# A change to a kernel

A Trainium2 kernel in raw Bass for eight cores. Each change is traced through the code before it is run; then its result is given, and at the end why.

## The inputs

From the reference program:

~~~python
kernel_name = 'mk_macaron_d2_jaxref_r4_f19e78'
~~~

The reference program's inputs, by name, type and shape, before any split over the cores:

~~~text
L0_attn_x: float32 [2, 2048, 256]
L0_attn_q_w: float32 [256, 256]
L0_attn_k_w: float32 [256, 256]
L0_attn_v_w: float32 [256, 256]
L0_attn_Wq: float32 [16, 16, 16]
L0_attn_Wk: float32 [16, 16, 16]
L0_attn_g_w: float32 [256, 256]
L0_attn_g_b: float32 [256]
L0_attn_base_decay_logits: float32 [16, 16]
L0_attn_out_w: float32 [256, 256]
L0_attn_out_b: float32 [256]
L0_attn_ln_g: float32 [256]
L0_attn_ln_b: float32 [256]
L0_ffn_Win: float32 [256, 64]
L0_ffn_bin_: float32 [64]
L0_ffn_W1: float32 [64, 16]
L0_ffn_b1: float32 [64, 16]
L0_ffn_W2: float32 [64, 16]
L0_ffn_b2: float32 [64]
L0_ffn_Wout: float32 [64, 256]
L0_ffn_bout: float32 [256]
L1_attn_Wq: float32 [256, 256]
L1_attn_Wk: float32 [256, 256]
L1_attn_Wv: float32 [256, 256]
L1_attn_Wo: float32 [256, 256]
L1_attn_bo: float32 [256]
L1_ffn_wqkv: float32 [2, 256, 1536]
L1_ffn_q_scale: float32 [2, 64]
L1_ffn_k_scale: float32 [2, 64]
L1_ffn_wo: float32 [2, 512, 256]
L1_ffn_ln_g: float32 [2, 256]
L1_ffn_ln_b: float32 [2, 256]
L1_ffn_w1: float32 [2, 256, 1364]
L1_ffn_b1: float32 [2, 1364]
L1_ffn_w2: float32 [2, 682, 256]
L1_ffn_b2: float32 [2, 256]
~~~

## The kernel

This version passes the check below. Parts that the changes do not touch are left out, as marked.

~~~python
from contextlib import ExitStack
import numpy as np
import concourse.bass as bass
from concourse import mybir
ACT = mybir.ActivationFunctionType
ALU = mybir.AluOpType
AX_X = mybir.AxisListType.X
F32 = mybir.dt.float32
BF16 = mybir.dt.bfloat16
F32R = mybir.dt.float32r
I32 = mybir.dt.int32
P = 128
NCORES = 8
BATCHES = 2
B, T, D = 1, 2048, 256
NT = B * T // P
WT = T // P
# ... lines 18 to 20 left out
NG = NT // G
EPS = 1e-5
QT = 6
QN = QT * P
# ... lines 25 to 30 left out
def pipeline(units, unroll, stages, each_step=None):
    def program(eng):
        last_lag = max(lag for lag, _ in stages)
        for n in range(units + last_lag):
            for lag, stage in stages:
                if 0 <= n - lag < units:
                    stage(n - lag, (n - lag) % unroll)
            if each_step:
                each_step(n)
    return program
def after_first(n):
    return n > 0
def wait_reuse(eng, sem, unit, depth, per=1):
    if unit >= depth:
        eng.wait_ge(sem, (unit - (depth - 1)) * per)
def wait_apart(eng, *waits):
    for sem, count in waits:
        if count > 0:
            eng.wait_ge(sem, count)
# ... lines 50 to 62 left out
    def __init__(self, sb, name, g=G):
# ... lines 64 to 69 left out
    def __init__(self, S, name="ln"):
        self.parts, self.mean_var, self.var_eps, self.rstd = (
            S(f"{name}_{x}") for x in ("parts", "mean_var", "var_eps", "rstd"))
def ln_stats(nc, dve, b, s, x, n, p):
    for j in range(b.g):
        at = (n * b.g + j) * D
        nc.vector.bn_stats(b.parts[:, p, j, :], x[:, at:at + D]).then_inc(s.parts, 1)
# ... lines 77 to 85 left out
def ln_apply(nc, dve, b, s, x, z, n, p, z_ready, slot=None):
    dve.wait_ge(s.rstd, n + 1)
    for j in range(b.g):
        at = (n * b.g + j) * D
        nc.vector.tensor_scalar(z[:, p if slot is None else slot, j, :], x[:, at:at + D], b.mean_var[:, p, j, 0:1],
                                b.rstd[:, p, j:j + 1], ALU.subtract, ALU.mult).then_inc(z_ready, 1)
class KanWeights:
    NF, MT = 64, 8
    LOADS = 6
    def __init__(self, nc, c, c_early, w):
        sb = lambda name, shape, dt=F32: c.enter_context(nc.sbuf_tensor("kan_" + name, shape, dt))
        sb_early = lambda name, shape: c_early.enter_context(nc.sbuf_tensor("kan_" + name, shape, F32))
        NF, MT = self.NF, self.MT
# ... lines 99 to 108 left out
    def load(self, eng, loaded):
        for to, src in self.copies:
            eng.dma_start(to, src).then_inc(loaded, 16)
def token_wise_kan(nc, x, ident, kan, consts, arrived=None, loaded=None, W=None, inner=None, prefetch=None):
    NF, MT = kan.NF, kan.MT
    with ExitStack() as c:
        sb = lambda name, shape, dt=F32: c.enter_context(nc.sbuf_tensor(f"ff{Sems.phases}_{name}", shape, dt))
        ps = lambda name, n: c.enter_context(nc.psum_tensor(f"ff{Sems.phases}_{name}", [P, n, 512], F32))
# ... lines 117 to 129 left out
        ps_t, ps_s, ps_b, ps_g, ps_o = ps("kan_pt", KD), ps("kan_ps", 1), ps("kan_pb", 2), ps("kan_pg", 1), ps("kan_po", 2)
        S = Sems(nc)
# ... lines 132 to 134 left out
        s_done, s_ready, split_a, split_ready = S("s_done"), S("s_ready"), S("split_a"), S("split_ready")
        spread_done, relu_done, g_halves, g_ready = S("spread_done"), S("relu_done"), S("g_done"), S("g_ready")
        out_done, x_done = S("out_done"), S("x_done")
        load = W.attention(S, 0, NG) if W else NoLoad()
# ... lines 139 to 142 left out
        with nc.Block() as block:
# ... lines 144 to 200 left out
            def _(act):
# ... lines 202 to 205 left out
                def turned(n, p):
                    wait_reuse(act, s_done, n, 2)
# ... lines 208 to 210 left out
                def s_out(n, p):
                    act.wait_ge(s_done, n + 1)
                    wait_reuse(act, split_ready, n, 2, 2)
                    nc.scalar.activation(s32[:, p, :], ps_s[:, 0, :], ACT.Identity, bias=b_in).then_inc(s_ready, 1)
                def relus(first, last):
                    def stage(n, p):
                        for j in range(first, last):
# ... lines 218 to 220 left out
                            nc.scalar.activation(h[:, j, :], ps_b[:, j % 2, :], ACT.Relu, bias=b1c[:, j:j + 1],
                                                 scale=w1c[:, j:j + 1]).then_inc(relu_done, 1)
# ... lines 223 to 226 left out
            def _(pe):
# ... lines 228 to 237 left out
                def project(n, p):
# ... lines 239 to 244 left out
                    last.then_inc(s_done, 1)
# ... lines 246 to 285 left out
class MemoryWeights:
    LOADS, SEL_LOADS = 8, 1
    def __init__(self, nc, c, w):
        sb = lambda name, shape, dt=F32: c.enter_context(nc.sbuf_tensor("mem_" + name, shape, dt))
# ... lines 290 to 303 left out
    def load(self, eng, loaded, sel_loaded):
        for to, src in self.copies:
            eng.dma_start(to, src).then_inc(loaded, 16)
        eng.dma_start(*self.sel_copy).then_inc(sel_loaded, 16)
def decay_memory(nc, x, ident, consts, w, loaded, sel_loaded):
    DH = 16
    with ExitStack() as c:
        sb = lambda name, shape, dt=F32: c.enter_context(nc.sbuf_tensor("mem_" + name, shape, dt))
# ... lines 312 to 316 left out
        with ExitStack() as c2:
            sb2 = lambda name, shape, dt=F32: c2.enter_context(nc.sbuf_tensor("mem_" + name, shape, dt))
            ps = lambda name, n: c2.enter_context(nc.psum_tensor("mem_" + name, [P, n, 512], F32))
# ... lines 320 to 336 left out
            with nc.Block() as block:
                @block.sync
                def _(sp):
                    def load_rope(n, p):
                        wait_reuse(sp, roped, n, 2, 8)
                        at = n % (NG // B)
                        sp.dma_start(rope[:, p, :, :], w.rope[:, :, ds(at * GT, GT)]).then_inc(rope_in[p], 16)
# ... lines 344 to 357 left out
                def _(act):
# ... lines 359 to 377 left out
                    def cast_sel(n, p):
                        if n == 0:
                            act.wait_ge(sel_loaded, 16)
                        some = slice(4 * n, 4 * n + 4)
                        nc.scalar.activation(w.sel[:, some, :], w.sel_f[:, some, :], ACT.Identity).then_inc(sel_cast, 1)
# ... lines 383 to 436 left out
                def _(pe):
# ... lines 438 to 477 left out
                    order = []
# ... lines 479 to 491 left out
def memory_scan(nc, q_r, k_g, v_p, decay, w):
    NC = T // GT
    UN = 4 * NC
    with ExitStack() as c:
        sb = lambda name, shape, dt=F32: c.enter_context(nc.sbuf_tensor("scan_" + name, shape, dt))
        ps = lambda name, n: c.enter_context(nc.psum_tensor("scan_" + name, [P, n, 512], F32))
# ... lines 498 to 502 left out
        S = Sems(nc)
# ... lines 504 to 582 left out
def memory_out(nc, x, consts, y, z, w):
    g, BANKS = 2, 4
    ng = NT // g
    with ExitStack() as c:
        sb = lambda name, shape, dt=F32: c.enter_context(nc.sbuf_tensor("mo_" + name, shape, dt))
# ... lines 588 to 590 left out
        ps_o = c.enter_context(nc.psum_tensor("mo_po", [P, BANKS, g * D], F32))
        S = Sems(nc)
        out_done, h_done, t2_done, x_done = (S(name) for name in ("out_done", "h_done", "t2_done", "x_done"))
        s = LnSems(S)
        with nc.Block() as block:
# ... lines 596 to 599 left out
            def _(pe):
                def out(n, p):
                    wait_reuse(pe, h_done, n, BANKS)
                    for j in range(g):
                        for hf in range(2):
                            at = hf * B * T + (n * g + j) * P
# ... lines 606 to 610 left out
            def _(dve):
# ... lines 612 to 625 left out
                def scale(n, p):
# ... lines 627 to 643 left out
MT = 6
# ... lines 645 to 649 left out
        self.size = size
        self.before = [sum(size[:n]) for n in range(len(size) + 1)]
# ... lines 652 to 670 left out
class LateNorm:
# ... lines 672 to 678 left out
    def sides(self, n, j):
        tile = self.groups.before[n] + j
        at = tile_at(self.first + tile)
        return self.inner[:, at:at + P], self.late[:, tile * P:(tile + 1) * P]
    def stats(self, dve, n, p):
        nc, groups = self.nc, self.groups
        dve.wait_ge(self.shifted[n], 32 * groups.size[n])
# ... lines 686 to 691 left out
    def scale(self, pool, n, p):
        ln_scale(self.nc, pool, self.ln, self.s, self.consts, n, p, self.groups.before[n + 1], self.groups.size[n])
class EnterInner:
# ... lines 695 to 706 left out
    def scale(self, pool, n, p):
# ... lines 708 to 716 left out
    def apply(self, act, n, p):
        act.wait_ge(self.shift_ready, n + 1)
        for j in range(self.g):
            at = tile_at(n * self.g + j)
# ... lines 721 to 724 left out
    own, before = n % 3, (n - 1) % 3
    return min(own, before), max(own, before), 2 if n == 0 else 0 if own < before else 1
class WeightLoad:
    COLS, RING = 512, 3
    def __init__(self, nc, S, stage, tag, matrices, steps):
        self.nc, self.stage, self.pieces = nc, stage, []
# ... lines 731 to 740 left out
    def issue(self, sp, n):
        for i, r, _, _, src in self.of_step(n):
            wait_reuse(sp, self.low_ready, i, self.RING)
            sp.dma_start(self.stage[:, r, :], src).then_inc(self.arrived[r], 16)
    def high(self, act, n):
        for i, r, high, _, _ in self.of_step(n):
            act.wait_ge(self.arrived[r], i // self.RING * 16 + 16)
# ... lines 748 to 757 left out
        self.stage = c.enter_context(nc.sbuf_tensor("lw_stage", [P, WeightLoad.RING, WeightLoad.COLS], F32))
# ... lines 759 to 770 left out
def window_attention(nc, inner, ident, consts, w, W, layer, masks, first, nt, skip, late, shifted, groups, norm):
    L_TURN, L_PROJ, L_QK, L_ATT, L_LATE = 0, 1, 2, 3, 4
# ... lines 773 to 775 left out
    with ExitStack() as c:
        sb = lambda name, shape, dt=F32: c.enter_context(nc.sbuf_tensor(tag + name, shape, dt))
# ... lines 778 to 801 left out
        ps = lambda name: c.enter_context(nc.psum_tensor(tag + name, [P, 512], F32))
        ps_qk = [ps("ps_q"), ps("ps_k")]
        ps_s = [ps("ps_s0"), ps("ps_s1")]
# ... lines 805 to 807 left out
        S = Sems(nc)
        load = W.mlp(S, layer, nt - 1)
        table_arrived = [S(f"table_in{i}") for i in range(3)]
        loaded, cleared, table_ready = S("loaded"), S("cleared"), S("table_ready")
# ... lines 812 to 817 left out
        s_done, max_done, nmx_ready, exp_done = S("s_done"), S("max_done"), S("nmx_ready"), S("exp_done")
        rsum_ready, p_turned, pT_ready = S("rsum_ready"), S("p_turned"), S("pT_ready")
        p_ready = [S("p_ready_first"), S("p_ready_second")]
        pv_done, oT_high, oT_low, wo_done, inner_done = (
# ... lines 822 to 828 left out
        with nc.Block() as block:
# ... lines 830 to 856 left out
            def _(pool):
                for part in hT:
                    nc.gpsimd.memset(part[:, 0, 1, 0:1].bitcast(F32), 0.0).then_inc(cleared, 1)
                for part in kT:
                    nc.gpsimd.memset(part[:, :, 2, :].bitcast(F32), 0.0).then_inc(cleared, 1)
                nc.gpsimd.memset(v[:, 3, :], 0.0).then_inc(cleared, 1)
# ... lines 863 to 885 left out
            def _(act):
# ... lines 887 to 894 left out
                def copy_v(n, u):
                    act.wait_ge(v_done, n + 1)
                    wait_reuse(act, pv_done, n - skip, 3, 4)
# ... lines 898 to 904 left out
                def turned_qk(n, u):
                    if n == 0:
                        act.wait_ge(cleared, 5)
                    wait_reuse(act, s_done, n - skip, 1, 2)
# ... lines 909 to 913 left out
                def exps(half):
                    def stage(n, u):
                        act.wait_ge(nmx_ready, (n - skip) * 2 + half + 1)
                        for hd in range(4 * half, 4 * half + 4):
                            nc.scalar.activation(pr[:, hd, :], pr[:, hd, :], ACT.Exp,
                                                 bias=nmx[:, u % 2, hd:hd + 1],
                                                 accum_out=sums[:, u % 2, hd:hd + 1]).then_inc(exp_done, 1)
                    return stage
                def normalise_first(n, u):
                    act.wait_ge(rsum_ready, (n - skip) * 2 + 1)
                    for hd in range(4):
                        nc.scalar.activation(pr[:, hd, :], pr[:, hd, :], ACT.Identity,
                                             scale=rsum[:, u % 2, hd:hd + 1]).then_inc(p_ready[0], 1)
                def p_out(*js):
                    def stage(n, u):
                        for j in js:
                            act.wait_ge(p_turned, (n - skip) * 4 + j + 1)
                            wait_reuse(act, pv_done, (n - skip) * 4 + j, 2)
# ... lines 932 to 934 left out
                def o_high(n, u):
                    act.wait_ge(pv_done, (n - skip) * 4 + 4)
# ... lines 937 to 944 left out
            def _(dve):
# ... lines 946 to 972 left out
                def sum_squares(n, u):
# ... lines 974 to 976 left out
                    nc.vector.reduce_sum(ss[:, u % 2, :], squares[:, :, :].rearrange("p i (h d) -> p (i h) d", h=HL),
                                         AX_X).then_inc(ss_done, 1)
# ... lines 979 to 992 left out
                def mask_max(half):
                    def stage(n, u):
# ... lines 995 to 997 left out
                        dve.wait_ge(s_done, (n - skip) * 2 + half + 1)
                        if n > skip:
                            dve.wait_ge(p_turned, (n - skip - 1) * 4 + 2 * half + 2)
                        for hd in range(4 * half, 4 * half + 4):
                            nc.vector.tensor_tensor_reduce(
                                out=pr[:, hd, :], in0=ps_s[hd % 2][:, hd // 2 % 2 * 256:hd // 2 % 2 * 256 + 256],
                                in1=mask[:, which, :], scale=1.0, scalar=-3.4e38, op0=ALU.add, op1=ALU.max,
                                accum_out=mx[:, u % 2, hd:hd + 1]).then_inc(max_done, 1)
                        dve.wait_ge(max_done, (n - skip) * 8 + 4 * half + 4)
                        some = slice(4 * half, 4 * half + 4)
# ... lines 1008 to 1010 left out
                def invert_sums(half):
                    def stage(n, u):
                        some = slice(4 * half, 4 * half + 4)
                        dve.wait_ge(exp_done, (n - skip) * 8 + 4 * half + 4)
                        nc.vector.reciprocal(rsum[:, u % 2, some], sums[:, u % 2, some]).then_inc(rsum_ready, 1)
                    return stage
                def normalise_second(n, u):
                    dve.wait_ge(rsum_ready, (n - skip) * 2 + 2)
                    for hd in range(4, 8):
                        nc.vector.tensor_scalar(pr[:, hd, :], pr[:, hd, :], rsum[:, u % 2, hd:hd + 1], None,
                                                ALU.mult).then_inc(p_ready[1], 1)
# ... lines 1022 to 1032 left out
            def _(pe):
                def turn_h(n, u):
                    if n > L_LATE + skip:
                        pe.wait_ge(inner_done, n - skip - L_LATE)
# ... lines 1037 to 1042 left out
                def project(i, out, done):
                    def stage(n, u):
                        if i == 0:
                            if n == 0:
                                pe.wait_ge(cleared, 2)
# ... lines 1048 to 1051 left out
                        if i == 2:
                            pe.wait_ge(hT_low, min(n + 2, nt) * 2)
                            wait_reuse(pe, inner_done, n - skip, L_LATE - L_PROJ + 1)
# ... lines 1055 to 1058 left out
                def turn_qk(n, u):
                    pe.wait_ge(qk_ready, n + 1)
                    wait_reuse(pe, qk_low, n, 1, 2)
                    wait_reuse(pe, max_done, n - skip, 1, 8)
# ... lines 1063 to 1067 left out
                def scores(half):
                    def stage(n, u):
                        if half == 0:
                            if n == skip:
                                pe.wait_ge(cleared, 5)
                            pe.wait_ge(qk_low, n * 2 + 2)
                        else:
                            pe.wait_ge(max_done, (n - skip) * 8 + 4)
                        low, high, _ = key_slots(n)
                        for j in range(2 * half, 2 * half + 2):
                            for e in range(2):
                                rows = slice(DL * e, DL * e + DL)
                                at = j % 2 * 256
                                last = add_products(nc, ps_s[e][:, at:at + 256].rearrange("p (s t) -> p s t", s=2), [
                                    (qT[a][rows, j, :], kT[b][rows, j, low:high + 1:high - low, :]) for a, b in PARTS_OF])
                        last.then_inc(s_done, 1)
                    return stage
                def turn_p(*js):
                    def stage(n, u):
                        for j in js:
                            pe.wait_ge(p_ready[j // 2], (n - skip) * 4 + j % 2 * 2 + 2)
# ... lines 1089 to 1091 left out
                            for e in range(2):
                                for slot in range(2):
                                    at = (2 * e + slot) * P
# ... lines 1095 to 1098 left out
                def weigh(*js):
                    def stage(n, u):
                        if js[0] == 0:
                            pe.wait_ge(v_ready, n + 1)
                            wait_reuse(pe, oT_low, n - skip, 1)
                        low, high, _ = key_slots(n)
                        windows = (n, n) if n == 0 else (n, n - 1) if n % 3 == low else (n - 1, n)
                        for j in js:
                            pe.wait_ge(pT_ready, (n - skip) * 4 + j + 1)
                            for slot in range(2):
                                vs = windows[slot] % 4 if n or slot == 0 else 3
                                for e in range(2):
                                    hd = 2 * j + e
                                    last = nc.tensor.matmul(ps_o[DL * e:DL * e + DL, j * P:(j + 1) * P],
                                                            v[:, vs, hd * DL:(hd + 1) * DL], pT[:, j % 2, 2 * e + slot, :],
                                                            start=(slot == 0), stop=(slot == 1))
                            last.then_inc(pv_done, 1)
                    return stage
# ... lines 1117 to 1133 left out
        last = nc.tensor.matmul(out, lhs, rhs, start=(i == 0), stop=(i == len(pairs) - 1))
    return last
def gated_mlp(nc, inner, ident, consts, w, W, layer, following, first, groups, late, norm, finish):
# ... lines 1137 to 1141 left out
    RING = MT + MT // 2
    tag = f"gm{Sems.phases}_"
    with ExitStack() as c:
        sb = lambda name, shape, dt=F32: c.enter_context(nc.sbuf_tensor(tag + name, shape, dt))
        ps = lambda name, n: c.enter_context(nc.psum_tensor(tag + "ps_" + name, [P, n, 512], F32))
# ... lines 1147 to 1157 left out
        S = Sems(nc)
        cols_in = S("cols_in")
        load = W.attention(S, following, ng + 1) if following is not None else NoLoad()
# ... lines 1161 to 1167 left out
        at = lambda n, j: tile_at(first + groups.before[n] + j)
        with nc.Block() as block:
# ... lines 1170 to 1247 left out
            def _(act):
# ... lines 1249 to 1260 left out
                def gelus(first, last):
                    def stage(n, p):
                        for m in range(first, last + 1):
# ... lines 1264 to 1272 left out
                            if m > first:
                                act.wait_ge(u_ready, n * MT + m)
                                if n * MT + m - 1 >= RING:
                                    act.wait_ge(out_done, groups.halves_before[(n * MT + m - 1 - RING) // MT + 1])
# ... lines 1277 to 1282 left out
            def _(pe):
                def turn(n, p):
                    wait_reuse(pe, zT_ready, n, 1, KD)
                    pe.wait_ge(z_ready, 2 * groups.before[n + 1])
                    turn_group(nc, ps_t, z, ident, p, groups.size[n]).then_inc(z_turned, 1)
                def hidden(first, last):
                    def stage(n, p):
                        pe.wait_ge(z_low, n * KD + KD)
                        for m in range(first, last):
                            both = ((1, ps_g, g_done, gelu_ready), (0, ps_a, a_done, u_ready))
                            for which, out, done, read in both if m < MT - 1 else both[:1]:
# ... lines 1294 to 1297 left out
                                at = (which * MT + m) * P
# ... lines 1299 to 1314 left out
HF, DF = 16, 16
NU = B * HF
CUTS = 2
PAIR_ROWS = ((0, 2), (1, 1))
DEPTH_S = DF * sum(many for _, many in PAIR_ROWS)
UPPER = P // 2
class FullWeights:
    def __init__(self, nc, c):
        self.wo = c.enter_context(nc.sbuf_tensor("full_wo", [P, KD, D], F32))
        self.bo = c.enter_context(nc.sbuf_tensor("full_bo", [P, D], F32))
def attention_inputs(nc, x, x_own, ident, consts, w, q_parts, k_parts, v_all, x_dram, x_stored, own, full, wo_in):
    rows_own, rows_dram = own
    tiles = [G] * NG + [QG] * (QT // QG)
    units = len(tiles)
    before = [sum(tiles[:u]) for u in range(units + 1)]
# ... lines 1330 to 1332 left out
    PAIRS = NT // 2
    with ExitStack() as c:
        sb = lambda name, shape, dt=F32: c.enter_context(nc.sbuf_tensor("ai_" + name, shape, dt))
        ps = lambda name, n: c.enter_context(nc.psum_tensor("ai_ps_" + name, [P, n, 512], F32))
# ... lines 1337 to 1342 left out
        S = Sems(nc)
# ... lines 1344 to 1352 left out
        with nc.Block() as block:
            @block.sync
            def _(sp):
# ... lines 1356 to 1359 left out
                def store(u, p):
                    to, at = (k_parts, first_col(u)) if is_key(u) else (q_parts, first_col(u) - T)
                    for m in range(2):
                        sp.wait_ge(low_ready, u * 2 + m + 1)
                        for part in range(CUTS):
                            sp.dma_start(to[8 * m:8 * m + 8, part, :, at:at + width(u)],
                                         parts[:, p, m, part, 0:width(u)].bitcast(F32)).then_inc(stored[p][m], 16)
                pipeline(units, 2, [(0, store)])(sp)
# ... lines 1368 to 1371 left out
            def _(pool):
                def scale(u, p):
                    ln_scale(nc, pool, ln, s, consts, u, p, before[u + 1], tiles[u])
                def gather(u, p):
# ... lines 1376 to 1378 left out
                    for t in range(2 * u, min(2 * u + 2, QT)):
# ... lines 1380 to 1382 left out
                pipeline(units, 2, [(0, scale), (0, gather)])(pool)
            @block.scalar
            def _(act):
# ... lines 1386 to 1397 left out
                def v_out(pair):
                    to_v = v_all[:, :].rearrange("p (h t d) -> p t h d", h=HF, t=WT)
                    act.wait_ge(v_done, pair + 1)
                    for j in range(2):
                        nc.scalar.activation(to_v[:, 2 * pair + j, :, :],
                                             ps_v[:, pair % 2, j * D:(j + 1) * D].rearrange("p (h d) -> p h d", h=HF),
                                             ACT.Identity).then_inc(v_ready, 1)
                pipeline(units, 2, [(1, turned), (2, tops), (2, early_pair(v_out))])(act)
                for pair in range(EARLY, PAIRS):
                    v_out(pair)
            @block.vector
            def _(dve):
                def statistics(u, p):
                    if u == NG:
                        dve.wait_ge(gathered, 16 * QT)
# ... lines 1413 to 1423 left out
                def cut(u, p):
                    for m in range(2):
                        at = u * 2 + m
                        dve.wait_ge(top_ready, at + 1)
                        top, low = (parts[:, p, m, i, 0:width(u)] for i in range(CUTS))
                        nc.vector.tensor_tensor(low, ps_q[:, 2 * p + m, 0:width(u)], top,
                                                ALU.subtract).then_inc(low_ready, 1)
                pipeline(units, 2, [(1, normalise), (0, statistics), (3, cut)])(dve)
            @block.tensor
            def _(pe):
# ... lines 1434 to 1445 left out
                            last = nc.tensor.matmul(ps_q[:, 2 * p + m, 0:width(u)],
                                                    wp[:, k, 1 if is_key(u) else 0, m * P:(m + 1) * P],
                                                    zT[:, k, first_col(u):first_col(u) + width(u)],
                                                    start=(k == 0), stop=(k == KD - 1))
                        last.then_inc(qk_done, 1)
                def v_products(pair):
                    if pair >= 2:
                        pe.wait_ge(v_ready, (pair - 1) * 2)
                    for j in range(2):
                        for k in range(KD):
                            last = nc.tensor.matmul(ps_v[:, pair % 2, j * D:(j + 1) * D],
                                                    zT[:, k, (2 * pair + j) * P:(2 * pair + j + 1) * P], wp[:, k, 2, :],
                                                    start=(k == 0), stop=(k == KD - 1))
                    last.then_inc(v_done, 1)
                pipeline(units, 2, [(1, turn), (2, products), (2, early_pair(v_products))])(pe)
                for pair in range(EARLY, PAIRS):
                    v_products(pair)
        S.close()
EARLY = 4
def early_pair(each):
    def stage(u, p):
        if 2 <= u < 2 + EARLY:
            each(u - 2)
    return stage
def attention_heads(nc, ident, q_parts, k_parts, v_all, o_all):
# ... lines 1471 to 1486 stand in the diff
        num = sb("num", [P, QH])
# ... lines 1488 to 1495 stand in the diff
        cleared, va_ready, m_done, max_done = (S(y) for y in ("cleared", "va_ready", "m_done", "max_done"))
        top_ready = S("top_ready")
        m2_high, m2_low, m2T_ready, m_placed = S("m2_high"), S("m2_low"), S("m2T_ready"), S("m_placed")
# ... lines 1499 to 1505 stand in the diff
                def load(n, u, at, arrived):
                    for part, many in PAIR_ROWS:
                        rows = slice(at, at + DF * many)
                        sp.dma_start(k_st[rows, u, :], k_parts[n, 0:many, :, :].rearrange("i d t -> (i d) t")).then_inc(
                            arrived, 16)
                        sp.dma_start(q_st[rows, u, :], q_parts[n, part, :, :].unsqueeze(0).to_broadcast(
# ... lines 1512 to 1523 stand in the diff
                    for a in range(4):
                        sp.dma_start(q_st[DEPTH_S:DEPTH_S + CUTS, u, :].rearrange(
                            "p (t a j) -> p t a j", t=QT, a=4)[:, :, a, :],
                            m2T[32 * a:32 * a + CUTS, :, :]).then_inc(m_placed, 16)
                pipeline(NU, 2, [(2, load_exp), (0, load_max), (2, place_max)])(sp)
            @block.gpsimd
            def _(pool):
                for i, (area, value) in enumerate(((m2[:, :, :].bitcast(F32), 0.0), (k_st[32:64, :, :], 1.0), (va[:, :, :, :], 1.0))):
                    if i:
                        pool.wait_ge(cleared, i)
                    nc.gpsimd.memset(area, value).then_inc(cleared, 1)
                pool.wait_ge(cleared, 3)
                def copy_v(n, u):
                    wait_apart(pool, (pv_done, (n - 1) * (WT // 2)))
                    nc.gpsimd.tensor_copy(va[:, u, :, 0:DF], v_all[:, n * (WT * DF):(n + 1) * (WT * DF)].rearrange(
                        "p (t d) -> p t d", t=WT)).then_inc(va_ready, 1)
                def finish_eps(n, u):
                    pool.wait_ge(sum_done, n + 1)
                    nc.gpsimd.tensor_scalar(den[:, 0, :, :], o_sum[:, :, :, DF], 1e-8, None, ALU.add).then_inc(den_step, 1)
                def finish(n, u):
                    pool.wait_ge(den_step, n * 2 + 2)
                    to = o_all[:, :].rearrange("p (c j r) -> p j c r", c=2, j=3)[:, :, :, n * DF:(n + 1) * DF]
                    nc.gpsimd.tensor_tensor(to, o_sum[:, :, :, 0:DF], den[:, 1, :, :].unsqueeze(3).to_broadcast([P, 3, 2, DF]),
                                            ALU.mult).then_inc(o_done, 1)
                pipeline(NU, 2, [(L_EXP, copy_v), (L_OUT, finish_eps), (L_OUT, finish)])(pool)
            @block.scalar
            def _(act):
                def max_high(n, u):
                    act.wait_ge(top_ready, n + 1)
                    wait_reuse(act, m2T_ready, n, 1)
                    nc.scalar.activation(m2[:, :, 0], mtop[:, u, :], ACT.Identity, scale=-1.0).then_inc(m2_high, 1)
# ... lines 1555 to 1572 stand in the diff
                def finish_sum(n, u):
                    dve.wait_ge(num_turned, n + 1)
                    wait_reuse(dve, o_done, n, 1)
                    nc.vector.tensor_copy(o_odd[:, :, :, :], turned[:, :, 1, :, 0:DF + 1]).then_inc(odd_done, 1)
                    dve.wait_ge(odd_done, n + 1)
                    nc.vector.tensor_tensor(o_sum[:, :, :, :], turned[:, :, 0, :, 0:DF + 1], o_odd[:, :, :, :],
                                            ALU.add).then_inc(sum_done, 1)
                def finish_inverse(n, u):
                    dve.wait_ge(den_step, n * 2 + 1)
                    nc.vector.reciprocal(den[:, 1, :, :], den[:, 0, :, :]).then_inc(den_step, 1)
# ... lines 1583 to 1595 stand in the diff
                    dve.wait_ge(m2_high, n + 1)
                    nc.vector.scalar_tensor_tensor(m2[:, :, 1], mtop[:, u, :], -1.0, m2[:, :, 0], ALU.mult,
                                                   ALU.subtract).then_inc(m2_low, 1)
                def turn_max(n, u):
                    dve.wait_ge(m2_low, n + 1)
# ... lines 1601 to 1609 stand in the diff
                    t, ch = divmod(i, KC)
# ... lines 1611 to 1630 stand in the diff
                    def stage(n, u):
# ... lines 1632 to 1643 stand in the diff
                def turn_out(n, u):
                    pe.wait_ge(num_ready, n + 1)
                    for j in range(3):
# ... lines 1647 to 1664 stand in the diff
    with ExitStack() as c:
        sb = lambda name, shape, dt=F32: c.enter_context(nc.sbuf_tensor("ao_" + name, shape, dt))
        ps = lambda name, n: c.enter_context(nc.psum_tensor("ao_ps_" + name, [P, n, 512], F32))
        wo, bo = full.wo, full.bo
        oT = sb("oT", [P, 2, KD, 2 * P])
        out = sb("out", [P, 4, 2 * D])
        ps_t, ps_o = ps("t", 2 * KD), ps("o", 2 * B)
        S = Sems(nc)
        enter = EnterInner(nc, sb, S, x, inner, consts, 2)
        keep = sb("keep", [P, 1])
        keep_in = S("keep_in")
        o_turned, oT_ready, out_done, out_ready, x_done = (
            S(y) for y in ("o_turned", "oT_ready", "out_done", "out_ready", "x_done"))
        with nc.Block() as block:
            @block.sync
            def _(sp):
                sp.dma_start(keep[:, :], keep_first).then_inc(keep_in, 16)
            @block.gpsimd
            def _(pool):
                enter.clear()
                pipeline(QT // 2, 2, [(0, lambda n, p: enter.scale(pool, n, p))])(pool)
            @block.tensor
            def _(pe):
                pe.wait_ge(wo_in, 32)
                def turn(n, p):
                    wait_reuse(pe, oT_ready, n, 2, KD)
                    for j in range(2 * B):
                        for k in range(KD):
                            at = (n * 2 * B + j) * D + k * P
                            last = nc.tensor.transpose(ps_t[:, p * KD + k, j * P:(j + 1) * P], o_all[:, at:at + P],
                                                       ident[:, :])
                    last.then_inc(o_turned, 1)
                def project(n, p):
                    pe.wait_ge(oT_ready, n * KD + KD)
                    wait_reuse(pe, out_ready, n, 2, B)
                    for b in range(B):
                        for t in range(2):
                            at = (t * B + b) * P
                            for k in range(KD):
                                last = nc.tensor.matmul(ps_o[:, p * B + b, t * D:(t + 1) * D], oT[:, p, k, at:at + P],
                                                        wo[:, k, :], start=(k == 0), stop=(k == KD - 1))
                        last.then_inc(out_done, 1)
                pipeline((QT // 2), 2, [(1, project), (0, turn)])(pe)
            @block.scalar
            def _(act):
# ... lines 1710 to 1714 left out
                pipeline((QT // 2), 2, [(0, turned), (1, lambda n, p: enter.apply(act, n, p))])(act)
            @block.vector
            def _(dve):
                dve.wait_ge(wo_in, 32)
                def add(n, p):
# ... lines 1720 to 1726 left out
                    for b in range(B):
                        xs = x[:, (b * WT + n * 2) * D:(b * WT + n * 2 + 2) * D]
# ... lines 1729 to 1733 left out
                pipeline(QT // 2, 2, [(0, add), (0, enter_stats)])(dve)
# ... lines 1735 to 1739 left out
def build(nc, ins, out):
    Sems.phases = 0
    x_stored, out_stored = nc.alloc_semaphore("x_stored"), nc.alloc_semaphore("out_stored")
    with ExitStack() as c:
        rows_own = c.enter_context(nc.sbuf_tensor("rows_own", [P, QT], I32))
        ident = c.enter_context(nc.sbuf_tensor("identity", [P, P], F32))
        consts = c.enter_context(nc.sbuf_tensor("consts", [P, 3, 16], F32))
        x = c.enter_context(nc.sbuf_tensor("x_tiles", [P, NT * D], F32))
# ... lines 1748 to 1750 left out
        q_parts = nc.dram_tensor("q_parts", [NU, CUTS, DF, QN], F32).ap()
        k_parts = nc.dram_tensor("k_parts", [NU, CUTS, DF, T], F32).ap()
        c_memory = c.enter_context(ExitStack())
        kan = KanWeights(nc, c, c_memory, of("k_"))
        memory = MemoryWeights(nc, c_memory, of("m_"))
        S_memory, S = Sems(nc), Sems(nc)
# ... lines 1757 to 1759 left out
        with nc.Block() as block:
# ... lines 1761 to 1768 left out
            def _(act):
                kan.load(act, kan_loaded)
# ... lines 1771 to 1775 left out
        token_wise_kan(nc, x, ident, kan, consts, arrived, kan_loaded,
                       prefetch=lambda sp: memory.load(sp, memory_loaded, sel_loaded))
# ... lines 1778 to 1781 left out
        W = LocalWeights(nc, c, of("l_"))
        inner = c.enter_context(nc.sbuf_tensor("inner", [P, (NT + 1) * D], F32))
# ... lines 1784 to 1786 left out
        x_own = c.enter_context(nc.sbuf_tensor("x_own", [P, QT * D], F32))
        with ExitStack() as c_full:
            o_all = c_full.enter_context(nc.sbuf_tensor("o_all", [P, QT * D], F32))
            v_all = c_full.enter_context(nc.sbuf_tensor("v_all", [P, NU * WT * DF], F32))
# ... lines 1791 to 1798 left out
        local_transformer(nc, x_own, inner, ident, consts, {**of("l_"), "table": ins["l_table_own"]}, W,
                          [ins["l_mask_own"], ins["l_mask"]], QT, HALO_TILES, OWN_GROUPS, rows(out), out_stored, False)
# ... lines 1801 to 1818 left out
def memory_arrays(q_w, k_w, v_w, Wq, Wk, g_w, g_b, base_decay_logits, out_w, out_b, ln_g, ln_b):
    proj = np.stack([by_block(a.T) for a in (q_w, k_w, v_w, g_w)], 2)
    rank = np.zeros((P, 8, P), np.float32)
    for m, (w, hf) in enumerate(((Wq, 0), (Wq, 1), (Wk, 0), (Wk, 1))):
        for h in range(8):
            at = slice(16 * h, 16 * h + 16)
# ... lines 1825 to 1848 left out
    last = 5 * P
# ... lines 1850 to 1868 left out
def rotary_table(first, tiles):
# ... lines 1870 to 1877 left out
    scale = base[None, :] ** power[:, None]
    scale = np.concatenate([scale, scale], 1)
# ... lines 1880 to 1887 left out
    own, before = np.where(j <= i, 0, far), np.where(j >= i, 0, far)
# ... lines 1889 to 1932 left out
~~~

## The check

Each version is built for the chip and then run in the instruction-level simulator with its race detector on. The run must end, and the outputs must be finite and agree with the reference within bounds. A version can fail by a data race, a semaphore race, a deadlock, NaN or inf, wrong values, a read of memory that it has not written, or a refusal by the build. The simulator fills memory that was never written with NaN and refuses most reads of bytes that still belong to an earlier tile.

## Change 1, to the kernel above

~~~diff
--- before.py
+++ after.py
@@ -1471,16 +1471,18 @@
     COLS = 512
     KC = T // COLS
     QH = QN // 2
-    NM = QT * KC
+    NM, PAIRS = QT * KC, QT * KC // 2
+    NX = WT * QN // COLS
     PM = 8
+    RING = PM * QN // COLS
     EXP_ROWS, MAX_ROWS = slice(0, DEPTH_S + CUTS), slice(UPPER, UPPER + DEPTH_S)
     with ExitStack() as c:
         sb = lambda name, shape, dt=F32: c.enter_context(nc.sbuf_tensor("ah_" + name, shape, dt))
         q_st = sb("q_st", [P, 2, QN])
         k_st = sb("k_st", [P, 2, T])
         va = sb("va", [P, 2, WT, 32])
-        pm = sb("pm", [P, PM, QN])
-        mpart = sb("mpart", [P, 2, QT, KC])
+        pm = sb("pm", [P, PM * QN])
+        mpart = sb("mpart", [P, 2, QT, KC // 2])
         mtop = sb("mtop", [P, 2, QT])
         m2 = sb("m2", [P, QT, 32], F32R)
         m2T = sb("m2T", [P, QT, 32])
@@ -1488,8 +1490,8 @@
         o_sum = sb("o_sum", [P, 3, 2, DF + 1])
         o_odd = sb("o_odd", [P, 3, 2, DF + 1])
         den = sb("den", [P, 2, 3, 2])
-        ps_m = [c.enter_context(nc.psum_tensor(f"ah_ps_m{i}", [P, COLS], F32)) for i in range(3)]
-        ps_s = [c.enter_context(nc.psum_tensor(f"ah_ps_s{i}", [P, 2, COLS], F32)) for i in range(2)]
+        ps_m = [c.enter_context(nc.psum_tensor(f"ah_ps_m{i}", [P, 2, COLS], F32)) for i in range(2)]
+        ps_s = [c.enter_context(nc.psum_tensor(f"ah_ps_s{i}", [P, COLS], F32)) for i in range(3)]
         ps_o = c.enter_context(nc.psum_tensor("ah_ps_o", [P, COLS], F32))
         S = Sems(nc)
         max_in, exp_in = [S(f"max_in{i}") for i in range(2)], [S(f"exp_in{i}") for i in range(2)]
@@ -1499,7 +1501,7 @@
         s_done, p_ready, pv_done, num_ready = (S(y) for y in ("s_done", "p_ready", "pv_done", "num_ready"))
         num_turned, odd_done, sum_done, den_step, o_done = S("num_turned"), S("odd_done"), S("sum_done"), S("den_step"), S("o_done")
         L_MAX, L_PLACE, L_EXP, L_LATE, L_OUT = 0, 1, 1, 2, 2
-        LATE = 6
+        LATE = 9
         with nc.Block() as block:
             @block.sync
             def _(sp):
@@ -1512,12 +1514,12 @@
                             [many, DF, QN])).then_inc(arrived, 16)
                         at += DF * many
                 def load_max(n, u):
+                    wait_reuse(sp, m_done, n, 2, PAIRS)
+                    load(n, u, UPPER, max_in[u])
+                def load_exp(n, u):
                     if n == 0:
                         sp.wait_ge(cleared, 3)
-                    wait_reuse(sp, m_done, n, 2, NM)
-                    load(n, u, UPPER, max_in[u])
-                def load_exp(n, u):
-                    wait_reuse(sp, s_done, n, 2, WT)
+                    wait_reuse(sp, s_done, n, 2, NX)
                     load(n, u, 0, exp_in[u])
                 def place_max(n, u):
                     sp.wait_ge(m2T_ready, n + 1)
@@ -1555,18 +1557,18 @@
                 def exps(first, last):
                     def stage(n, u):
                         for i in range(first, last):
-                            act.wait_ge(s_done, n * WT + i + 1)
-                            wait_apart(act, (pv_done, (n * WT + i - PM) // 2 + 1))
-                            nc.scalar.activation(pm[:, i % PM, :].rearrange("p (a t) -> p a t", a=2),
-                                                 ps_s[i % 2][:, :, 0:QH], ACT.Exp, scale=DF ** -0.5).then_inc(p_ready, 1)
+                            act.wait_ge(s_done, n * NX + i + 1)
+                            wait_apart(act, (pv_done, (n * NX + i - RING) // 3 + 1))
+                            nc.scalar.activation(pm[:, i % RING * COLS:(i % RING + 1) * COLS], ps_s[i % 3][:, :], ACT.Exp,
+                                                 scale=DF ** -0.5).then_inc(p_ready, 1)
                     return stage
                 def numerators(n, u):
                     act.wait_ge(pv_done, (n + 1) * (WT // 2))
                     wait_reuse(act, num_turned, n, 1)
                     nc.scalar.activation(num[:, :], ps_o[:, 0:QH], ACT.Identity).then_inc(num_ready, 1)
-                pipeline(NU, 2, [(L_LATE, exps(WT - LATE, WT - LATE + 1)), (L_PLACE, max_high),
-                                 (L_LATE, exps(WT - LATE + 1, WT)), (L_EXP, exps(0, 2)), (L_OUT, numerators),
-                                 (L_EXP, exps(2, WT - LATE))])(act)
+                pipeline(NU, 2, [(L_LATE, exps(NX - LATE, NX - LATE + 1)), (L_PLACE, max_high),
+                                 (L_LATE, exps(NX - LATE + 1, NX)), (L_EXP, exps(0, 3)), (L_OUT, numerators),
+                                 (L_EXP, exps(3, NX - LATE))])(act)
             @block.vector
             def _(dve):
                 turned = ps_o[:, 0:QH].rearrange("p (j e c r) -> p j e c r", j=3, e=2, c=2)
@@ -1583,13 +1585,15 @@
                 def maxima(first, last):
                     def stage(n, u):
                         for i in range(first, last):
-                            dve.wait_ge(m_done, n * NM + i + 1)
+                            dve.wait_ge(m_done, n * PAIRS + i + 1)
                             if i == 0:
                                 wait_reuse(dve, top_ready, n, 2)
-                            nc.vector.reduce_max(mpart[:, u, i // KC, i % KC:i % KC + 1], ps_m[i % 3][:, :], AX_X).then_inc(max_done, 1)
+                            nc.vector.reduce_max(mpart[:, u, i // 2, i % 2:i % 2 + 1],
+                                                 ps_m[i % 2][:, :, :].rearrange("p a k -> p (a k)"),
+                                                 AX_X).then_inc(max_done, 1)
                     return stage
                 def top(n, u):
-                    dve.wait_ge(max_done, n * NM + NM)
+                    dve.wait_ge(max_done, n * PAIRS + PAIRS)
                     wait_reuse(dve, m2_low, n, 2)
                     nc.vector.reduce_max(mtop[:, u, :], mpart[:, u, :, :], AX_X).then_inc(top_ready, 1)
                 def max_low(n, u):
@@ -1601,9 +1605,9 @@
                     wait_reuse(dve, m_placed, n, 1, 4 * 16)
                     nc.vector.transpose(m2T[:, :, :].rearrange("p t j -> p (t j)"),
                                         m2[:, :, :].rearrange("p t j -> p (t j)").bitcast(F32)).then_inc(m2T_ready, 1)
-                pipeline(NU, 2, [(L_MAX, maxima(0, 2)), (L_PLACE, max_low), (L_PLACE, turn_max), (L_MAX, maxima(2, 14)),
-                                 (L_OUT, finish_sum), (L_MAX, maxima(14, 18)), (L_OUT, finish_inverse),
-                                 (L_MAX, maxima(18, NM)), (L_MAX, top)])(dve)
+                pipeline(NU, 2, [(L_MAX, maxima(0, 1)), (L_PLACE, max_low), (L_PLACE, turn_max), (L_MAX, maxima(1, 7)),
+                                 (L_OUT, finish_sum), (L_MAX, maxima(7, 9)), (L_OUT, finish_inverse),
+                                 (L_MAX, maxima(9, PAIRS)), (L_MAX, top)])(dve)
             @block.tensor
             def _(pe):
                 def for_max(i):
@@ -1611,20 +1615,26 @@
                     def stage(n, u):
                         if i == 0:
                             pe.wait_ge(max_in[u], (n // 2 + 1) * 16 * 2 * len(PAIR_ROWS))
-                        wait_reuse(pe, max_done, n * NM + i, 3)
-                        nc.tensor.matmul(ps_m[i % 3][:, :], q_st[MAX_ROWS, u, t * P:(t + 1) * P].bitcast(F32R),
-                                         k_st[MAX_ROWS, u, ch * COLS:(ch + 1) * COLS].bitcast(F32R), start=True,
-                                         stop=True).then_inc(m_done, 1)
-                    return stage
-                def for_exp(t):
+                        if i % 2 == 0:
+                            wait_reuse(pe, max_done, n * PAIRS + i // 2, 2)
+                        mm = nc.tensor.matmul(ps_m[i // 2 % 2][:, i % 2, :], q_st[MAX_ROWS, u, t * P:(t + 1) * P].bitcast(F32R),
+                                              k_st[MAX_ROWS, u, ch * COLS:(ch + 1) * COLS].bitcast(F32R), start=True, stop=True)
+                        if i % 2 == 1:
+                            mm.then_inc(m_done, 1)
+                    return stage
+                def for_exp(i):
                     def stage(n, u):
-                        if t == 0:
+                        if i == 0:
                             pe.wait_ge(exp_in[u], (n // 2 + 1) * 16 * 2 * len(PAIR_ROWS))
                             pe.wait_ge(m_placed, (n + 1) * 4 * 16)
-                        wait_reuse(pe, p_ready, n * WT + t, 2)
-                        for a in range(2):
-                            last = nc.tensor.matmul(ps_s[t % 2][:, a, 0:QH], k_st[EXP_ROWS, u, t * P:(t + 1) * P].bitcast(F32R),
-                                                    q_st[EXP_ROWS, u, a * QH:(a + 1) * QH].bitcast(F32R), start=True, stop=True)
+                        wait_reuse(pe, p_ready, n * NX + i, 3)
+                        at = 0
+                        while at < COLS:
+                            t, q = divmod(i * COLS + at, QN)
+                            size = min(COLS - at, QN - q)
+                            last = nc.tensor.matmul(ps_s[i % 3][:, at:at + size], k_st[EXP_ROWS, u, t * P:(t + 1) * P].bitcast(F32R),
+                                                    q_st[EXP_ROWS, u, q:q + size].bitcast(F32R), start=True, stop=True)
+                            at += size
                         last.then_inc(s_done, 1)
                     return stage
                 def weigh(pair):
@@ -1632,12 +1642,12 @@
                         if pair == 0:
                             pe.wait_ge(va_ready, n + 1)
                             wait_reuse(pe, sum_done, n, 1)
-                        pe.wait_ge(p_ready, n * WT + 2 * pair + 2)
+                        pe.wait_ge(p_ready, n * NX + 3 * pair + 3)
                         for t in (2 * pair, 2 * pair + 1):
                             for a in range(2):
                                 at = 32 * (2 * (t % 2) + a)
                                 last = nc.tensor.matmul(ps_o[at:at + 32, 0:QH], va[:, u, t, :],
-                                                        pm[:, t % PM, a * QH:(a + 1) * QH],
+                                                        pm[:, t % PM * QN + a * QH:t % PM * QN + (a + 1) * QH],
                                                         start=(pair == 0), stop=(pair == WT // 2 - 1))
                         last.then_inc(pv_done, 1)
                     return stage
@@ -1647,18 +1657,16 @@
                         last = nc.tensor.transpose(ps_o[:, j * P:(j + 1) * P], num[:, j * P:(j + 1) * P], ident[:, :])
                     last.then_inc(num_turned, 1)
                 order = []
-                for j in range(WT):
-                    t = (j - LATE) % WT
+                for j in range(NX):
+                    i = (j - LATE) % NX
                     lag = L_EXP if j >= LATE else L_LATE
-                    some = list(range(j * NM // WT, (j + 1) * NM // WT))
-                    order += [(lag, for_exp(t)), (L_MAX, for_max(some[0]))]
-                    if t in (0, 1):
-                        order.append((L_OUT, weigh(WT // 2 - 2 + t)))
-                    if t == 2:
+                    order += [(lag, for_exp(i)), (L_MAX, for_max(j))]
+                    if i >= 8 and i % 3 == 2:
+                        order.append((lag, weigh((i - 8) // 3)))
+                    if i in (1, 2):
+                        order.append((L_OUT, weigh(WT // 2 - 3 + i)))
+                    if i == 4:
                         order.append((L_OUT, turn_out))
-                    if t >= 4 and t % 2 == 0:
-                        order.append((lag, weigh(t // 2 - 2)))
-                    order += [(L_MAX, for_max(i)) for i in some[1:]]
                 pipeline(NU, 2, order)(pe)
         S.close()
 def attention_out(nc, x, inner, ident, consts, full, wo_in, o_all, keep_first):
~~~

### Trace

1. Diff by hunk.
- Constants: NM=6*4=24, PAIRS=12, NX=16*768/512=24, RING=8*768/512=12.
- SBUF: `pm` becomes flat, same bytes; `mpart` shrinks to [P,2,6,2].
- PSUM: `ps_m` becomes 2 tensors of 2 banks, `ps_s` 3 of 1 bank.
- LATE goes from 6 to 9.
- sync: the `cleared` wait moves from `load_max` to `load_exp`; reuse counts become PAIRS and NX.
- scalar: `exps` works in 512-column chunks over a ring of 12.
- vector: `maxima` takes two banks at a time.
- tensor: `for_max` increments on odd i, `for_exp` is split at 768-column tiles, and `weigh` waits on 3 chunks per pair. The order list is rewritten.

2. Space. `ps_m` takes 4 banks, `ps_s` 3, `ps_o` 1: 8 of 8, 2 KiB each. `pm` is 6144 fp32 in both versions. Neither total grows.

3. Moved wait, first half: the bytes that `load_max` writes. `load(n, u, UPPER, max_in[u])` writes partitions 64..111, since DEPTH_S=48. The pool memsets cover `m2`, `k_st[32:64]` and `va`. Partitions 32..63 and 64..111 are disjoint. `load_exp` writes partitions 0..47, which do overlap 32..63, and it now waits `cleared` 3 at n=0. `place_max(0)` comes later on sync. The DMAs are covered.

4. Moved wait, second half: what else rested on it? `m2` is cleared by `memset(m2[:, :, :].bitcast(F32), 0.0)` on gpsimd, which raises `cleared` to 1. `max_high` on scalar writes `m2[:, :, 0]`. Its waits are `top_ready >= n + 1` and `wait_reuse(act, m2T_ready, n, 1)`, which is empty at n=0. For unit 0, going back from `top_ready` 1:
- `top(0)` waits `max_done` 12; `wait_reuse(dve, m2_low, 0, 2)` is empty.
- `maxima` waits `m_done` 1..12; the `top_ready` reuse wait is empty.
- `for_max` waits `max_in[0] >= 64` and, from pair 2, `max_done`.
- `load_max(0)` on sync now has only `wait_reuse(sp, m_done, 0, 2, PAIRS)`, empty.

Before the change the last link waited `cleared` 3, so the whole chain followed the memsets. Now no link names `cleared`.

5. Could program order supply the edge? Sync runs step 0 `load_max(0)`, step 1 `load_max(1)`, step 2 `load_exp(0)` with the `cleared` wait. The load of unit 0 precedes it. On scalar, step 0 has nothing at lag 0, and in step 1 the `L_LATE` stage is out of range, so `max_high(0)` is the first instruction of the block. On vector the `den_step` and `num_turned` waits belong to `L_OUT` stages at step 2, while `max_low(0)` and `turn_max(0)` run at step 1. On tensor, step 0 runs only `for_max`; `va_ready` is waited on in `weigh(0)`, later. No route from gpsimd reaches `max_high(0)`.

6. What is left unordered: the gpsimd write of all of `m2` against scalar's write of column 0, vector's read of column 0 and write of column 1 in `max_low`, and `turn_max`'s read of all 32 columns. The Trainium skill states that engines run in parallel and synchronise only through semaphores. In time the memset probably finishes well before 24 matmuls and 12 reductions, so the values would likely be right, but nothing orders the accesses. This is a write-write race on `m2`.

7. Max path. Pair i covers matmuls 2i and 2i+1. For i=0: t=0, ch 0,1, entry [0,0]. For i=5: matmuls 10,11, t=2, ch 2,3, entry [2,1]. For i=11: t=5, entry [5,1]. The wait at even i covers both banks: pair 2 waits `max_done` 1. The increment sits on the odd matmul; the skill states that MATMULs complete in program order, so the even one is included.

8. Exp path. For i=0: t=0, q 0..511. For i=1: t=0 q 512..767, then t=1 q 0..255. For i=2: t=1 q 256..767. For i=23: t=15 q 256..767. Each piece stays in one bank. The flat ring of 12*512=6144 matches 8*768, so `t % PM * QN` finds its columns. Reuse at i=12 waits pv_done 1, and pair 0 is exactly chunks 0..2. For i=14: also 1; i=15: 2. `weigh(pair)` waits 3*pair+3, complete chunks. Closed.

9. Does the order list deadlock? At j=9 `for_exp(0)` begins unit n-1. `weigh(6)` and `weigh(7)` follow i=1 and i=2 of the next unit (j=10, 11), and `turn_out` follows i=4 (j=13). Scalar's `exps(0, 3)` of the next unit needs pv_done of 5 pairs of the previous one, already issued by then; `numerators` follows and needs `weigh(7)`, issued after `for_exp(2)`. `for_exp(4)` needs `exps` 1. `turn_out` then gets `num_ready`. `weigh(0)` at i=8 (j=17) waits `sum_done`; `finish_sum` follows `maxima(1, 7)`, whose last matmul is j=13. Matmul j=16 needs the reduction of pair 6, which precedes `finish_sum`. `for_exp(19)` at j=4 needs `exps` 16, behind `max_high`, whose `top_ready` closed in the previous step. No cycle appears.

10. `exps(6)` of the next unit needs 7 pairs, met by `weigh(6)`; i=9 needs 8, met by `weigh(7)`. `load_exp` waits `s_done` of 24 per unit, matching one increment per `for_exp`; `load_max` waits 12, matching `PAIRS`.

11. Weighing: the layout, ring and order changes hold on the printed lines. The one fault is the lost edge from the `m2` memset to `max_high(0)`, `max_low(0)` and `turn_max(0)`, absent on every schedule and met in the first unit. Forecast: the race detector reports a data race on `m2`. The residual doubt is that it might miss accesses far apart in time.

Verdict before the run: it fails with a data race (chance of passing: 10 in 100).

### Result

The version failed with a data race.

~~~text
RaceCondition: Single-core race (core 0)
WRITE(ah_m2) without proper synchronization with prior op WRITE(ah_m2) which is Pool instruction #393, but this WRITE is only synchronized with Pool instructions through #392.
Prior Instruction I-16591 :  PL Memset out=[dt.float32@ah_m2_set:[[192, 128], [1, 192]]] mode=Const constant=0  update:S[cleared_16]++1
Current Instruction I-16694 : ACT Activation wait:S[top_ready_16]>=1 out=[dt.float32r@ah_m2_set:[[192, 128], [32, 6]]] in=[dt.float32@ah_mtop_set:[[12, 128], [1, 6]], 0, -1, 0] func=ActivationFunctionType.Identity  update:S[m2_high_16]++1
~~~

## Trying a fix

Steps 4 to 6 found this fault. Pool #393 is the `ah_m2` memset, adding 1 to `cleared_16`; ACT I-16694 is `max_high(0)`, waiting only for `top_ready_16`. It must wait for `cleared`; waiting there leaves `load_max` early, and `m2_high` and `m2_low` carry the order to vector.

~~~diff
--- before.py
+++ after.py
@@ -1552,4 +1552,6 @@
             def _(act):
                 def max_high(n, u):
+                    if n == 0:
+                        act.wait_ge(cleared, 1)
                     act.wait_ge(top_ready, n + 1)
                     wait_reuse(act, m2T_ready, n, 1)
~~~

Count 1 is the increment of the `m2` memset. The two later increments come after gpsimd waits for the earlier counts, so they are ordered after the one counted here and should raise no semaphore race. The memsets wait for nothing on scalar, so no cycle forms. `max_low(0)` and `turn_max(0)` follow through `m2_high` and `m2_low`. The space total is unchanged. The remaining risk is a second fault in the new rings or order list. Chance of passing: 90 in 100.

The patched version passed the check.

The run confirms that one edge from the `m2` memset to `max_high(0)` is enough, and that the count of 1 raises no semaphore race; the patched version was not run on a chip. The patch cures the fault: it adds a real order before the first write of `m2` on scalar. It gives up nothing of the change, since `load_max` still starts without `cleared`. The edge need not be a wait in `max_high` itself: putting the wait back into `load_max` would order the write through `top_ready` as before, but would take back the early start of that load.

## Why change 1 failed

In the passing kernel `load_max` began with `if n == 0: sp.wait_ge(cleared, 3)`, and that wait alone protected the first write of `m2`. The deciding rule, from the Trainium skill's architecture overview, is that engines run in parallel and synchronise only through semaphores.

On a chip the hazard exists: a late memset would zero the negated maxima. The memset likely finishes before 24 matmuls and 12 reductions, so actual damage is unclear and not run.

The trace in hindsight. The forecast before the run was right. Steps 4 and 5 decided it: they followed `top_ready` 1 back to a `load_max(0)` without `cleared`, and found `max_high(0)` first on scalar. The result settles the doubt in step 11 that the detector might miss accesses far apart in time. The patched version keeps the new layout and order, which supports steps 7 to 10 in the simulator only. Step 6's remark that the memset probably finishes first is a guess about timing, not run.

To carry over. When a wait moves to a later stage, list every buffer whose initialisation its semaphore covers, and follow each first use on other engines back to a wait that still reaches the memset, not just the buffer written beside the old wait.
